# Splitting the shared expert's weights into fp16 halves across stage 0 and the start of stage 1

A Trainium2 kernel in raw Bass, reviewed for correctness before it was run.

## The reference

~~~python
import numpy as np
import jax
import jax.numpy as jnp
def _softmax(x, axis=-1):
    return jax.nn.softmax(x, axis=axis)
def _gelu(x):
    return jax.nn.gelu(x, approximate=True)
def _silu(x):
    return jax.nn.silu(x)
def _sigmoid(x):
    return jax.nn.sigmoid(x)
def _layernorm(x, axis=-1, eps=1e-05):
    m = jnp.mean(x, axis=axis, keepdims=True)
    v = jnp.var(x, axis=axis, keepdims=True)
    return (x - m) / jnp.sqrt(v + eps)
def _scatter_add(tgt, idx, src, axis=0):
    return tgt.at[idx].add(src)
def _segment_sum(src, seg, n):
    return jax.ops.segment_sum(src, seg, n)
kernel_name = 'mk_recurrent_d1_jaxref_r4_894da2'
def setup_inputs(seed: int=0):
    np.random.seed(seed)
    _w = jnp.asarray
    def _L0_attn_setup():
        import jax, jax.numpy as jnp
        import numpy as np
        HIDDEN = 512
        KEY = 512
        EPS = 1e-05
        key = jax.random.key(seed)
        k1, k2, k3 = jax.random.split(key, 3)
        B, S = (4, 512)
        x = jax.random.normal(k1, (B, S, HIDDEN), dtype=jnp.float32)
        bq = 1.0 / np.sqrt(HIDDEN)
        qkv = jax.random.uniform(k2, (HIDDEN, KEY * 3), minval=-bq, maxval=bq, dtype=jnp.float32)
        bo = 1.0 / np.sqrt(KEY)
        o_proj = jax.random.uniform(k3, (KEY, HIDDEN), minval=-bo, maxval=bo, dtype=jnp.float32)
        gamma = jnp.ones((HIDDEN,), dtype=jnp.float32)
        beta = jnp.zeros((HIDDEN,), dtype=jnp.float32)
        return {'x': x, 'qkv': qkv, 'o_proj': o_proj, 'gamma': gamma, 'beta': beta}
    _L0_attn_in = _L0_attn_setup()
    def _L0_ffn_setup():
        import jax, jax.numpy as jnp
        import numpy as np
        from jax import lax
        E = 8
        K = 2
        D = 512
        H = 352
        NS = 2
        B, T = (2, 512)
        EPS = 1e-20
        HS = H * NS
        def _silu(v):
            return v * jax.nn.sigmoid(v)
        key = jax.random.key(seed)
        ks = jax.random.split(key, 8)
        s = 0.02
        return {'x': jax.random.normal(ks[0], (B, T, D), jnp.float32), 'router_w': jax.random.normal(ks[1], (E, D), jnp.float32) * 0.006, 'wg': jax.random.normal(ks[2], (E, D, H), jnp.float32) * s, 'wu': jax.random.normal(ks[3], (E, D, H), jnp.float32) * s, 'wd': jax.random.normal(ks[4], (E, H, D), jnp.float32) * s, 'sg': jax.random.normal(ks[5], (D, HS), jnp.float32) * s, 'su': jax.random.normal(ks[6], (D, HS), jnp.float32) * s, 'sd': jax.random.normal(ks[7], (HS, D), jnp.float32) * s}
    _L0_ffn_in = _L0_ffn_setup()
    _d = {'L0_attn_x': _L0_attn_in['x'], 'L0_attn_qkv': _L0_attn_in['qkv'], 'L0_attn_o_proj': _L0_attn_in['o_proj'], 'L0_attn_gamma': _L0_attn_in['gamma'], 'L0_attn_beta': _L0_attn_in['beta'], 'L0_ffn_router_w': _L0_ffn_in['router_w'], 'L0_ffn_wg': _L0_ffn_in['wg'], 'L0_ffn_wu': _L0_ffn_in['wu'], 'L0_ffn_wd': _L0_ffn_in['wd'], 'L0_ffn_sg': _L0_ffn_in['sg'], 'L0_ffn_su': _L0_ffn_in['su'], 'L0_ffn_sd': _L0_ffn_in['sd']}
    _x0 = _d['L0_attn_x']
    _d['L0_attn_x'] = jax.random.normal(jax.random.fold_in(jax.random.key(seed), 1), (4, 1024, 512), dtype=_x0.dtype)
    del _x0
    return _d
def reference(L0_attn_x, L0_attn_qkv, L0_attn_o_proj, L0_attn_gamma, L0_attn_beta, L0_ffn_router_w, L0_ffn_wg, L0_ffn_wu, L0_ffn_wd, L0_ffn_sg, L0_ffn_su, L0_ffn_sd):
    def _L0_attn_ref(x, qkv, o_proj, gamma, beta):
        import jax, jax.numpy as jnp
        import numpy as np
        HIDDEN = 512
        KEY = 512
        EPS = 1e-05
        residual = x
        mu = jnp.mean(x, axis=-1, keepdims=True)
        var = jnp.mean((x - mu) ** 2, axis=-1, keepdims=True)
        x_norm = (x - mu) / jnp.sqrt(var + EPS) * gamma + beta
        q = x_norm @ qkv[:, :KEY]
        k = x_norm @ qkv[:, KEY:2 * KEY]
        v = x_norm @ qkv[:, 2 * KEY:]
        scale = 1.0 / jnp.sqrt(jnp.float32(KEY))
        scores = jnp.einsum('bsk,btk->bst', q, k) * scale
        S_len = x.shape[1]
        causal = jnp.tril(jnp.ones((S_len, S_len), dtype=bool))
        scores = jnp.where(causal[None], scores, -jnp.inf)
        attn = jax.nn.softmax(scores, axis=-1)
        out = attn @ v
        out = out @ o_proj
        return out + residual
    def _L0_ffn_ref(x, router_w, wg, wu, wd, sg, su, sd):
        import jax, jax.numpy as jnp
        import numpy as np
        from jax import lax
        E = 8
        K = 2
        D = 512
        H = 352
        NS = 2
        B, T = (2, 512)
        EPS = 1e-20
        HS = H * NS
        def _silu(v):
            return v * jax.nn.sigmoid(v)
        b, t, d = x.shape
        xf = x.reshape(b * t, d)
        n = xf.shape[0]
        gates = jax.nn.softmax(xf @ router_w.T, axis=-1)
        topv, topi = lax.top_k(gates, K)
        masked = jnp.zeros_like(gates).at[jnp.arange(n)[:, None], topi].set(topv)
        masked = masked / (masked.sum(axis=-1, keepdims=True) + EPS)
        def step(acc, p):
            wg_e, wu_e, wd_e, g_e = p
            y = _silu(xf @ wg_e) * (xf @ wu_e) @ wd_e
            return (acc + y * g_e[:, None], None)
        routed, _ = lax.scan(step, jnp.zeros_like(xf), (wg, wu, wd, masked.T))
        shared = _silu(xf @ sg) * (xf @ su) @ sd
        return (routed + shared).reshape(b, t, d)
    x = L0_attn_x
    xn = _layernorm(x, axis=-1)
    s = _L0_attn_ref(xn, L0_attn_qkv, L0_attn_o_proj, L0_attn_gamma, L0_attn_beta)
    g = _silu(_L0_ffn_ref(xn, L0_ffn_router_w, L0_ffn_wg, L0_ffn_wu, L0_ffn_wd, L0_ffn_sg, L0_ffn_su, L0_ffn_sd))
    x = x + s * g
    return x
_drawn_inputs = setup_inputs
def setup_inputs(seed=0):
    import zlib
    import numpy as np
    out = dict(_drawn_inputs(seed))
    spreads = {'L0_attn_gamma': (1.0, 0.6), 'L0_attn_beta': (0.0, 0.8)}
    factors = {'L0_attn_qkv': 8.0,
     'L0_attn_o_proj': 8.0,
     'L0_ffn_router_w': 4.543,
     'L0_ffn_wg': 3.986,
     'L0_ffn_wu': 3.902,
     'L0_ffn_wd': 3.905}
    for name, (base, spread) in spreads.items():
        noise = np.random.default_rng([zlib.crc32(name.encode()), seed]).standard_normal(out[name].shape)
        drawn = base * np.exp(spread * noise) if base else spread * noise
        out[name] = jnp.asarray(drawn.astype(out[name].dtype))
    for name, factor in factors.items():
        out[name] = (out[name] * factor).astype(out[name].dtype)
    return out
~~~

## The kernel before

This version passed the check below.

Parts that the change does not touch are left out, as marked.

~~~python
from contextlib import ExitStack
import concourse.bass as bass
from concourse import mybir
F32, F16 = mybir.dt.float32, mybir.dt.float16
I32, U32 = mybir.dt.int32, mybir.dt.uint32
ALU = mybir.AluOpType
ACT = mybir.ActivationFunctionType
AX = mybir.AxisListType.X
P = 128
S_XN = 64.0
S_W = 256.0
S_H = 16.0
S_QKVO = 64.0
S_FOLD = 16.0
S_X2 = 16.0
S_Q = 4.0
LN_P = 6.931471805599453
EPS_LN = 1e-5
EPS_GATE = 1e-20
def mixture_attention_kernel(nc, x, qkv, o_proj, gamma, beta, router_w, wg, wu, wd, sg, su, sd, out):
    B, S, D = x.shape
    E, _, H = wg.shape
    N = B * S
    KC = D // P
    NT = N // P
    HC = -(-H // P)
    HP = HC * P
    HR = H - (HC - 1) * P
    NS = sg.shape[1] // H
    SLOT_TILES = 2 * NT + E - 1
    X_FLAT = x.rearrange("b s d -> (b s) d")
    OUT_FLAT = out.rearrange("b s d -> (b s) d")
    xn_rows = nc.dram_tensor("xn_rows", [N, D], F32, kind="Internal").ap()
    shared_rows = nc.dram_tensor("shared_rows", [N, D], F32, kind="Internal").ap()
    slot_rows = nc.dram_tensor("slot_rows", [SLOT_TILES * P, D], F32, kind="Internal").ap()
    folded = nc.dram_tensor("folded", [P, 2 * KC * 2 * D], F16, kind="Internal").ap()
    with ExitStack() as ctx:
        def sb(name, shape, dt):
            return ctx.enter_context(nc.sbuf_tensor(name, shape, dt))
        def sem(name):
            return ctx.enter_context(nc.semaphore(name))
        def wait(eng, s, value):
            if not (isinstance(value, int) and value <= 0):
                eng.wait_ge(s, value)
        def wait_apart(eng, s, value, settled, settled_at):
            if not isinstance(value, int):
                value = eng.to_reg(value)
            eng.wait_ge(settled, settled_at)
            eng.wait_ge(s, value)
        wide = [ctx.enter_context(nc.psum_tensor(f"pair{i}", [P, 1024], F32)) for i in range(2)]
        banks = [wide[i // 2][:, (i % 2) * 512:(i % 2 + 1) * 512] for i in range(4)]
        banks += [ctx.enter_context(nc.psum_tensor(f"bank{i}", [P, 512], F32)) for i in range(4, 8)]
# ... lines 53 to 70 left out
        arena = sb("arena", [P, 100 * 1024], F16)
        def carve(at, shape, dt):
            n = 1
            for s in shape:
# ... lines 75 to 84 left out
            return v, at + size
        w_in, end = carve(0, [E, KC, 2, 2 * H], F16)
        w_down, end = carve(end, [E, HC, 2, D], F16)
        routed_end = end
        shared_in, end = carve(end, [NS, KC, 2, 2 * H], F16)
        shared_down, end = carve(end, [NS, HC, 2, D], F16)
        xb = []
        for _ in range(4):
            v_, end = carve(end, [D], F32)
            xb.append(v_)
        work_at = end
        x_loaded = [sem(f"x_loaded{r}") for r in range(4)]
        fold_stored = sem("fold_stored")
        stats_step = sem("stats_step")
        var_ready = sem("var_ready")
        seed_ready = sem("seed_ready")
        root_step = sem("root_step")
        rstd_kept = sem("rstd_kept")
        xn_ready = sem("xn_ready")
        half_set = sem("half_set")
        def seed(pool, t, u):
            pool.wait_ge(var_ready, t + 1)
            pool.tensor_tensor(root_seed[:, u:u + 1], var_eps[:, u:u + 1], minus_half[:, :],
                               ALU.pow).then_inc(seed_ready, 1)
        def stats(dve, t, r, e):
            u = r % 2
            dve.wait_ge(x_loaded[r], (e + 1) * 16)
            nc.vector.bn_stats(moments[:, u, :], xb[r]).then_inc(stats_step, 1)
            wait_apart(dve, stats_step, 3 * t + 1, half_set, 1)
            nc.vector.bn_aggr(mean_var[:, u, :], moments[:, u, :]).then_inc(stats_step, 1)
            dve.wait_ge(stats_step, 3 * t + 2)
            nc.vector.tensor_scalar(var_eps[:, u:u + 1], mean_var[:, u, 1:2], EPS_LN, None, ALU.add
                            ).then_inc(var_ready, 1)
            nc.vector.tensor_copy(mean[:, bass.ds(t, 1)], mean_var[:, u, 0:1]).then_inc(stats_step, 1)
        def normalise(dve, t, r):
            u = r % 2
            s = root_seed[:, u:u + 1]
            dve.wait_ge(seed_ready, t + 1)
            nc.vector.scalar_tensor_tensor(root[:, 0:1], s, s, var_eps[:, u:u + 1], ALU.mult, ALU.mult
                                   ).then_inc(root_step, 1)
            dve.wait_ge(root_step, 3 * t + 1)
            nc.vector.tensor_scalar(root[:, 1:2], root[:, 0:1], -0.5, 1.5, ALU.mult, ALU.add).then_inc(root_step, 1)
            dve.wait_ge(root_step, 3 * t + 2)
            nc.vector.scalar_tensor_tensor(root[:, 2:3], root[:, 1:2], S_XN, s, ALU.mult, ALU.mult
                                   ).then_inc(root_step, 1)
            nc.vector.tensor_tensor(rstd[:, bass.ds(t, 1)], root[:, 1:2], s, ALU.mult).then_inc(rstd_kept, 1)
            dve.wait_ge(root_step, 3 * t + 3)
            nc.vector.tensor_scalar(xb[r], xb[r], mean_var[:, u, 0:1], root[:, 2:3], ALU.subtract, ALU.mult
                            ).then_inc(xn_ready, 1)
        PARTS = ((0, 0), (0, 1), (1, 0))
        def stage0():
            w_qkv, at = carve(0, [KC, 3 * D], F32)
            w_o, at = carve(at, [KC, D], F32)
            turned, at = carve(at, [3, KC, 2, D], F16)
            o_split, at = carve(at, [KC, 2, D], F16)
            fold, at = carve(at, [2, KC, 2, D], F16)
            raw_gate, at = carve(at, [KC, NS * H], F32)
            raw_up, at = carve(at, [KC, NS * H], F32)
            raw_down, at = carve(at, [NS, HC, D], F32)
            rw, at = carve(at, [D], F32)
            affine, at = carve(at, [P], F32)
            assert at <= routed_end
            ident_zeroed = sem("ident_zeroed")
            ident_ready = sem("ident_ready")
            qkv_loaded = [sem(f"qkv_loaded{m}") for m in range(3)]
            o_loaded = sem("o_loaded")
            small_loaded = sem("small_loaded")
            shared_loaded = [sem(f"shared_w_loaded{m}") for m in range(3)]
            pads_zeroed = sem("pads_zeroed")
            small_turned = sem("small_turned")
            affine_ready = sem("affine_ready")
            rw_hi = sem("rw_hi")
            rw_lo = sem("rw_lo")
            group_done = sem("fold_group_done")
            hi_done = sem("fold_hi_done")
            lo_done = sem("fold_lo_done")
            shared_hi = sem("shared_w_hi")
            shared_lo = sem("shared_w_lo")
            groups = ([("turn", m, n) for m in range(2) for n in range(KC)]
                      + [("product", 0, k) for k in range(KC // 2)] + [("turn", 2, n) for n in range(KC)]
                      + [("product", 0, k) for k in range(KC // 2, KC - 1)] + [("split", 0, n) for n in range(KC)]
                      + [("product", 0, KC - 1)] + [("product", 1, k) for k in range(KC)])
            GROUPS = len(groups)
            in_banks = [g for g in range(GROUPS) if groups[g][0] != "split"]
            def group_target(g):
                kind, m, n = groups[g]
                if kind == "turn":
                    return turned[:, m, n], S_QKVO
                if kind == "split":
                    return o_split[:, n], S_QKVO
                return fold[:, m, n], S_FOLD / (S_QKVO * S_QKVO)
            def group_source(g):
                if groups[g][0] == "split":
                    return w_o[:, groups[g][2], :]
                return banks[in_banks.index(g) % 7][:, :]
            def splits_after(g):
                n = g - (GROUPS - KC - 1)
                return range(2 * n, 2 * n + 2) if 0 <= n < KC else ()
            splits = []
            for b in range(NS):
                for m, raw in enumerate((raw_gate, raw_up)):
                    splits.append((m, raw[:, :, b * H:(b + 1) * H],
                                   lambda part, b=b, m=m: shared_in[:, b, :, part, m * H:(m + 1) * H]))
            for b in range(NS):
                splits.append((2, raw_down[:, b, 0:HC - 1, :], lambda part, b=b: shared_down[:, b, 0:HC - 1, part, :]))
                splits.append((2, raw_down[0:HR, b, HC - 1, :], lambda part, b=b: shared_down[0:HR, b, HC - 1, part, :]))
            DOWN_LOADS = 2 * NS
            def shared_wait(eng, m):
                eng.wait_ge(shared_loaded[m], 16 * (DOWN_LOADS if m == 2 else 1))
            with nc.Block() as block:
                @block.sync
                def _(sp):
                    q_rows = qkv.rearrange("(c p) n -> p c n", p=P)
                    for m in range(3):
                        cols = slice(m * D, (m + 1) * D)
                        sp.dma_start(w_qkv[:, :, cols], q_rows[:, :, cols]).then_inc(qkv_loaded[m], 16)
                    sp.dma_start(w_o, o_proj.rearrange("(c p) n -> p c n", p=P)).then_inc(o_loaded, 16)
                    for r in range(3):
                        sp.dma_start(xb[r], X_FLAT[r * P:(r + 1) * P, :]).then_inc(x_loaded[r], 16)
                    sp.dma_start(raw_gate, sg.rearrange("(c p) n -> p c n", p=P)).then_inc(shared_loaded[0], 16)
                    sp.dma_start(raw_up, su.rearrange("(c p) n -> p c n", p=P)).then_inc(shared_loaded[1], 16)
                    for b in range(NS):
                        rows, whole = sd[b * H:(b + 1) * H, :], (HC - 1) * P
                        sp.dma_start(raw_down[:, b, 0:HC - 1, :], rows[0:whole, :].rearrange("(c p) n -> p c n", p=P)
                                     ).then_inc(shared_loaded[2], 16)
                        sp.dma_start(raw_down[0:HR, b, HC - 1, :], rows[whole:H, :]).then_inc(shared_loaded[2], 16)
                    for m in range(2):
                        sp.wait_ge(lo_done, GROUPS - (1 - m) * KC)
# ... lines 213 to 215 left out
                def _(pool):
# ... lines 217 to 220 left out
                    if HR < P:
                        pool.wait_ge(ident_ready, 1)
                        pool.memset(shared_down[HR:P, :, HC - 1], 0.0).then_inc(pads_zeroed, 1)
                        pool.wait_ge(pads_zeroed, 1)
                    pool.memset(minus_half[:, :], -0.5).then_inc(half_set, 1)
# ... lines 226 to 229 left out
                def _(pe):
                    pe.wait_ge(ident_ready, 1)
                    for turn, g in enumerate(in_banks):
# ... lines 233 to 236 left out
                        if kind == "turn":
                            if n == 0:
                                pe.wait_ge(qkv_loaded[m], 16)
                            for k in range(KC):
                                last = pe.transpose(bank[:, k * P:(k + 1) * P],
                                                    w_qkv[:, k, m * D + n * P:m * D + (n + 1) * P], ident[:, :])
                        else:
                            if n == 0:
                                pe.wait_ge(lo_done, g if m == 0 else g - 1)
                            left = turned[:, 0 if m == 0 else 2]
                            right = turned[:, 1] if m == 0 else o_split
                            for c in range(KC):
                                for i, (a, b) in enumerate(PARTS):
                                    last = pe.matmul(bank[:, :], left[:, c, a, n * P:(n + 1) * P], right[:, c, b, :],
                                                     start=(c == 0 and i == 0), stop=(c == KC - 1 and i == 2))
                        last.then_inc(group_done, 1)
                    pe.wait_ge(small_loaded, 48)
                    for c in range(KC):
                        pe.transpose(banks[7][:, c * E:(c + 1) * E], rw[0:E, c * P:(c + 1) * P], ident[0:E, 0:E])
                    pe.transpose(banks[7][:, KC * E:KC * E + 2 * KC], affine[0:2 * KC, :],
                                 ident[0:2 * KC, 0:2 * KC]).then_inc(small_turned, 1)
                @block.scalar
                def _(act):
                    act.dma_start(rw[0:E, :], router_w).then_inc(small_loaded, 16)
                    act.dma_start(affine[0:KC, :], gamma.rearrange("(c p) -> c p", p=P)).then_inc(small_loaded, 16)
                    act.dma_start(affine[KC:2 * KC, :], beta.rearrange("(c p) -> c p", p=P)).then_inc(small_loaded, 16)
                    def split_hi(n):
                        m, src, target = splits[n]
                        shared_wait(act, m)
                        nc.scalar.activation(target(0), src, ACT.Copy, scale=S_W).then_inc(shared_hi, 1)
                    for g in range(GROUPS):
                        if groups[g][0] == "split":
                            act.wait_ge(o_loaded, 16)
                        else:
                            act.wait_ge(group_done, in_banks.index(g) + 1)
                        to, scale = group_target(g)
                        nc.scalar.activation(to[:, 0, :], group_source(g), ACT.Copy, scale=scale).then_inc(hi_done, 1)
                        for n in splits_after(g):
                            split_hi(n)
                    act.wait_ge(small_turned, 1)
                    nc.scalar.activation(rw_split[:, :, 0, :], banks[7][:, 0:KC * E].rearrange(
                        "p (c e) -> p c e", c=KC), ACT.Copy, scale=S_W).then_inc(rw_hi, 1)
                    nc.scalar.activation(affine_s[:, :, :], banks[7][:, KC * E:KC * E + 2 * KC].rearrange(
                        "p (a c) -> p a c", a=2), ACT.Copy, scale=S_X2).then_inc(affine_ready, 1)
                @block.vector
                def _(dve):
                    def split_lo(n):
                        m, src, target = splits[n]
                        shared_wait(dve, m)
                        dve.wait_ge(shared_hi, n + 1)
                        nc.vector.scalar_tensor_tensor(target(1), src, S_W, target(0), ALU.mult, ALU.subtract
                                                       ).then_inc(shared_lo, 1)
                    for g in range(GROUPS):
                        if groups[g][0] == "split":
                            dve.wait_ge(o_loaded, 16)
                        dve.wait_ge(hi_done, g + 1)
                        to, scale = group_target(g)
                        nc.vector.scalar_tensor_tensor(to[:, 1, :], group_source(g), scale, to[:, 0, :],
                                                       ALU.mult, ALU.subtract).then_inc(lo_done, 1)
                        for n in splits_after(g):
                            split_lo(n)
                        if g == GROUPS - KC:
                            stats(dve, 0, 0, 0)
                            stats(dve, 1, 1, 0)
                        if g == GROUPS - KC + 1:
                            normalise(dve, 0, 0)
                    dve.wait_ge(rw_hi, 1)
                    dve.wait_ge(affine_ready, 1)
                    nc.vector.scalar_tensor_tensor(
                        rw_split[:, :, 1, :], banks[7][:, 0:KC * E].rearrange("p (c e) -> p c e", c=KC), S_W,
                        rw_split[:, :, 0, :], ALU.mult, ALU.subtract).then_inc(rw_lo, 1)
        def turn_rows(pe, rows, bank, chunks):
            for c in range(chunks):
                last = pe.transpose(bank[:, c * P:(c + 1) * P], rows[:, c * P:(c + 1) * P], ident[:, :])
            return last
        def gate_up(pe, xt, weights, g_bank, u_bank):
            for c in range(KC):
                for i, (a, b) in enumerate(PARTS):
                    for bank, col in ((g_bank, 0), (u_bank, H)):
                        last = pe.matmul(bank[:, 0:H], xt[:, a, c, :], weights(c, b, col),
                                         start=(c == 0 and i == 0), stop=(c == KC - 1 and i == 2))
            return last
        def down(pe, ht, weights, bank, start, stop):
# ... lines 320 to 326 left out
        UNIT_SCALE = 1.0 / (S_XN * S_W)
        H_SCALE = S_H / (S_XN * S_W)
        Y_SCALE = 1.0 / (S_H * S_W)
        def stage1():
# ... lines 331 to 364 left out
            down_lo = sem("down_lo")
            def over_tiles(eng, tile):
                for r in range(4):
                    tile(r, r, 0, False)
# ... lines 369 to 379 left out
            def down_rows(r):
                return P if r < HC - 1 else HR
            def w_in_part(e, r, part):
                return w_in[:, bass.ds(e, 1), r, part, :].rearrange("p e n -> p (e n)")
            def w_down_part(e, r, part):
                return w_down[0:down_rows(r), bass.ds(e, 1), r, part, :].rearrange("p e n -> p (e n)")
            with nc.Block() as block:
                @block.sync
                def _(sp):
# ... lines 389 to 396 left out
                    def load_weights(t, r, e):
# ... lines 398 to 403 left out
                        if r < HC:
                            wait(sp, down_lo, 3 * e + r - 1 if r else 3 * e)
                            rows = down_rows(r)
                            sp.dma_start(down_stage[u][0:rows, :],
# ... lines 408 to 428 left out
                def _(pool):
                    pool.memset(sbuf[0][:, H:HP], 0.0).then_inc(pads, 1)
                    pool.memset(sbuf[1][:, H:HP], 0.0).then_inc(pads, 1)
                    if HR < P:
                        pool.wait_ge(pads, 2)
                        pool.memset(w_down[HR:P, :, HC - 1], 0.0).then_inc(down_padded, 1)
                        pool.wait_ge(down_padded, 1)
                    with pool.Fori(1, NT // 2) as i:
# ... lines 437 to 439 left out
                def _(pe):
# ... lines 441 to 456 left out
                    def unit_turn(n, b):
                        pe.wait_ge(h_ready, n + 1)
                        wait(pe, ht_lo, n)
                        turn_rows(pe, sbuf[b], ht_bank, HC).then_inc(h_turned, 1)
                    def unit_down(n, t, b):
                        pe.wait_ge(ht_lo, n + 1)
                        if b == 0:
                            wait(pe, y_ready, t)
                        down(pe, ht[b], lambda c, s: shared_down[:, b, c, s, :], y_bank,
                             b == 0, b == 1).then_inc(y_done, 1)
                    pe.wait_ge(pads, 2)
                    tile_turn(0, 0)
                    def tile(t, r, e, last):
                        router(t, r % 2)
                        for b in range(2):
                            n = 2 * t + b
                            if b == 1 and not last:
                                tile_turn(t + 1, (r + 1) % 4)
                            unit_in(n, r % 2, b)
                            if not early(n, 1):
                                unit_turn(n - 1, 1 - b)
                            if not early(n, 2):
                                unit_down(n - 2, t - 1, b)
                    over_tiles(pe, tile)
                    unit_turn(2 * NT - 1, 1)
                    unit_down(2 * NT - 2, NT - 1, 0)
                    unit_down(2 * NT - 1, NT - 1, 1)
                @block.scalar
                def _(act):
                    def x_high(t, u):
                        act.wait_ge(x_turned, t + 1)
                        wait(act, gu_done, 2 * t - 2)
                        nc.scalar.copy(xt[u][:, 0], chunked(xt_bank, KC)).then_inc(xt_hi, 1)
                    def silu(n, b):
                        act.wait_ge(gu_done, n + 1)
                        wait(act, h_turned, n - 1)
                        nc.scalar.activation(sbuf[b][:, 0:H], g_banks[b][:, 0:H], ACT.Silu,
                                             scale=UNIT_SCALE).then_inc(silu_done, 1)
                    def h_high(n, b):
                        act.wait_ge(h_turned, n + 1)
                        wait(act, y_done, n - 1)
                        nc.scalar.copy(ht[b][:, 0], chunked(ht_bank, HC)).then_inc(ht_hi, 1)
                    def in_high(t, r, e):
                        act.wait_ge(in_loaded[r % 2], (2 * e + r // 2 + 1) * 32)
                        nc.scalar.activation(w_in_part(e, r, 0), in_stage[r % 2], ACT.Copy, scale=S_W).then_inc(in_hi, 1)
                    def down_high(r, e):
                        act.wait_ge(down_loaded[r % 2], (2 * e + r // 2 + 1 if r % 2 == 0 else e + 1) * 16)
                        nc.scalar.activation(w_down_part(e, r, 0), down_stage[r % 2][0:down_rows(r), :], ACT.Copy,
                                             scale=S_W).then_inc(down_hi, 1)
                    def y_copy(t):
                        act.wait_ge(y_done, 2 * t + 2)
                        wait(act, y_stored, t * 16)
                        nc.scalar.activation(y_out, y_bank[:, :], ACT.Copy, scale=Y_SCALE).then_inc(y_ready, 1)
                    x_high(0, 0)
                    def tile(t, r, e, last):
                        silu(2 * t, 0)
                        if not early(t, 1):
                            h_high(2 * t - 1, 1)
                        in_high(t, r, e)
                        if not last:
                            x_high(t + 1, (r + 1) % 2)
                        silu(2 * t + 1, 1)
                        h_high(2 * t, 0)
                        if r < HC:
                            down_high(r, e)
                        if not early(t, 1):
                            y_copy(t - 1)
# ... lines 524 to 526 left out
                    y_copy(NT - 1)
                @block.vector
                def _(dve):
                    v = nc.vector
                    def x_low(t, u):
                        dve.wait_ge(xt_hi, t + 1)
# ... lines 533 to 538 left out
                    def h_low(n, b):
                        dve.wait_ge(ht_hi, n + 1)
                        v.tensor_tensor(ht[b][:, 1], chunked(ht_bank, HC), ht[b][:, 0], ALU.subtract
                                        ).then_inc(ht_lo, 1)
                    def in_low(t, r, e):
                        dve.wait_ge(in_hi, t + 1)
                        v.scalar_tensor_tensor(w_in_part(e, r, 1), in_stage[r % 2], S_W, w_in_part(e, r, 0),
                                               ALU.mult, ALU.subtract).then_inc(in_lo, 1)
                    def down_low(r, e):
                        dve.wait_ge(down_hi, 3 * e + r + 1)
                        v.scalar_tensor_tensor(w_down_part(e, r, 1), down_stage[r % 2][0:down_rows(r), :], S_W,
                                               w_down_part(e, r, 0), ALU.mult, ALU.subtract).then_inc(down_lo, 1)
                    def keep_logits(t):
                        dve.wait_ge(logits_done, t + 1)
                        v.tensor_copy(logits[:, bass.ds(t, 1), :].rearrange("p t e -> p (t e)"),
                                      logit_bank[:, 0:E]).then_inc(logits_kept, 1)
                    x_low(0, 0)
                    def tile(t, r, e, last):
                        if not late(t, 1):
                            normalise(dve, t + 1, (r + 1) % 4)
                        if not late(t, 2):
                            stats(dve, *ahead(t, r, e, 2))
                        hidden(2 * t, 0)
                        if not early(t, 1):
                            h_low(2 * t - 1, 1)
                        keep_logits(t)
                        in_low(t, r, e)
                        if not last:
                            x_low(t + 1, (r + 1) % 2)
                        hidden(2 * t + 1, 1)
                        h_low(2 * t, 0)
                        if r < HC:
                            down_low(r, e)
                    over_tiles(dve, tile)
                    h_low(2 * NT - 1, 1)
        def stage2():
# ... lines 575 to 580 left out
            W = SLOT_TILES
# ... lines 582 to 622 left out
            with nc.Block() as block:
# ... lines 624 to 649 left out
                CONSTS = 9
                @block.scalar
                def _(act):
                    act.wait_ge(exp_asked, 1)
                    nc.scalar.activation(pe_x, rest, ACT.Exp, scale=UNIT_SCALE).then_inc(exp_done, 1)
                    act.wait_ge(exp_asked, 2)
                    nc.scalar.activation(e2, g2, ACT.Exp, scale=UNIT_SCALE).then_inc(exp_done, 1)
                @block.tensor
                def _(pe):
# ... lines 659 to 672 left out
                def _(dve):
# ... lines 674 to 695 left out
                    v.tensor_tensor(both16, pick[0], pick[1], ALU.add).then_inc(picks_ready, 1)
                    v.tensor_tensor(rest, logits[:, :, :], over_experts(top[0]), ALU.subtract).then_inc(exp_asked, 1)
                    v.tensor_tensor(g2, top[1], top[0], ALU.subtract).then_inc(exp_asked, 1)
                    dve.wait_ge(ranks_done, 1)
                    by_expert = count_bank[:, 0:NT * E].rearrange("p (t e) -> p e t", e=E)
# ... lines 701 to 758 left out
        def stage3():
# ... lines 760 to 769 left out
            T = SLOT_TILES
# ... lines 771 to 786 left out
            def early(j, n):
                return isinstance(j, int) and j < n
            def over_slots(eng, tile, peeled, done=0):
                for j in range(done, peeled):
                    tile(j, j % 2, j // 2, False)
# ... lines 792 to 795 left out
            with nc.Block() as block:
# ... lines 797 to 823 left out
                def _(pe):
# ... lines 825 to 836 left out
                    def unit_turn(j, u):
                        pe.wait_ge(h_ready, j + 1)
                        wait(pe, ht_lo, j)
                        turn_rows(pe, bufs["s", u], ht_bank, HC).then_inc(h_turned, 1)
                    def unit_down(j, u):
                        e = pe.value_load(expert_of[0:1, bass.ds(j, 1)], min_val=0, max_val=E - 1)
# ... lines 843 to 861 left out
                def _(act):
# ... lines 863 to 866 left out
                    def h_high(j, u):
                        act.wait_ge(h_turned, j + 1)
                        wait(act, y_done, j - 1)
                        nc.scalar.copy(bufs["ht", u][:, 0], chunked(ht_bank, HC)).then_inc(ht_hi, 1)
                    def y_copy(j, u, k):
                        act.wait_ge(y_done, j + 1)
                        wait(act, y_stored[u], k * 16)
                        nc.scalar.activation(bufs["y", u], y_bank[u][:, :], ACT.Copy, scale=Y_SCALE).then_inc(y_ready, 1)
                    def slot_tile(j, u, k, last):
                        if not last:
# ... lines 877 to 881 left out
                        nc.scalar.activation(bufs["s", u][:, 0:H], g_banks[u][:, 0:H], ACT.Silu,
                                             scale=UNIT_SCALE).then_inc(silu_done, 1)
                        if not early(j, 1):
                            h_high(j - 1, 1 - u)
# ... lines 886 to 891 left out
                def _(dve):
                    v = nc.vector
                    def x_low(j, u):
                        dve.wait_ge(xt_hi, j + 1)
                        v.tensor_tensor(bufs["xt", u][:, 1], chunked(xt_bank, KC), bufs["xt", u][:, 0],
                                        ALU.subtract).then_inc(xt_lo, 1)
                    def h_low(j, u):
                        dve.wait_ge(ht_hi, j + 1)
                        v.tensor_tensor(bufs["ht", u][:, 1], chunked(ht_bank, HC), bufs["ht", u][:, 0],
                                        ALU.subtract).then_inc(ht_lo, 1)
                    def slot_tile(j, u, k, last):
                        if not last:
# ... lines 904 to 912 left out
        def stage4():
            QT = S // P
            ORDER = list(range(1, QT, 2)) + list(range(QT - 2, -1, -2))
            HALF = 512
            TH = HALF // P
            NH = S // HALF
            XG = NH * KC
            QG = NH * KC
            PG = QG + QT
            BEGIN_GROUP, END_GROUP = {3: 0, 6: 1, 9: 2, 12: 3, 15: 4}, {5: 0, 8: 1, 11: 2, 14: 3}
            BEGIN_STEP, END_STEP = {2: 5, 3: 6, 4: 7}, {1: 4, 3: 5, 4: 6, 5: 7}
# ... lines 924 to 949 left out
            Q_SCALE = S_Q / (S_FOLD * S_X2)
            SOFT = 1.0 / (S_Q * S_X2 * float(D) ** 0.5)
# ... lines 952 to 989 left out
            def turn_groups(t):
                return sum(-(-(tile_of(s) + 1) // 4) for s in range(t))
            def proj_target(g_, part):
                if g_ < QG:
                    h, ch = g_ // KC, g_ % KC
# ... lines 995 to 998 left out
            with nc.Block() as block:
# ... lines 1000 to 1088 left out
                def _(pe):
# ... lines 1090 to 1099 left out
                    def project(b, g_):
                        if g_ == 0:
                            pe.wait_ge(x2_lo, b * XG + (KC if b == 0 else XG))
                        if g_ == KC and b == 0:
                            pe.wait_ge(x2_lo, XG)
# ... lines 1105 to 1185 left out
                def _(act):
# ... lines 1187 to 1194 left out
                    def proj_high(b, g_):
                        act.wait_ge(proj_done, b * PG + g_ + 1)
                        nc.scalar.activation(proj_target(g_, 0), proj_bank(g_)[:, :], ACT.Copy,
                                             scale=Q_SCALE).then_inc(proj_hi, 1)
                    def probs(t):
                        u = t % 2
                        w = (tile_of(t) + 1) * P
                        act.wait_ge(bias_ready, t + 1)
                        wait(act, p_turned, turn_groups(t - 1) if t > 0 else 0)
                        wait(act, inv_ready, t - 3)
                        nc.scalar.activation(c["p", u][:, 0:w], wide[u][:, 0:w], ACT.Exp, bias=c["bias", u],
                                             scale=SOFT, accum_out=sums[:, t % 4:t % 4 + 1]).then_inc(exp_done, 1)
                    def pt_high(t):
                        i = tile_of(t)
# ... lines 1209 to 1214 left out
                    def begin(t):
                        u = t % 2
                        for n in range(2):
                            act.wait_ge(y_loaded[n][u], (t // 2 + 1) * 16)
                            nc.scalar.activation(c[f"y{n}", u], c[f"y{n}", u], ACT.Copy,
                                                 scale=gate[:, n, place(t):place(t) + 1]).then_inc(y_gated, 1)
                    def end(t):
                        u = t % 2
                        act.wait_ge(f_ready, t + 1)
                        wait(act, g_made, t - 1)
                        nc.scalar.activation(c["th", u], c["f", u], ACT.Tanh, scale=0.5).then_inc(tanh_done, 1)
                    def normal(t):
                        u, p = t % 2, place(t)
# ... lines 1228 to 1265 left out
                def _(dve):
                    v = nc.vector
                    def x2_normal(b, h):
                        dve.wait_ge(x2_loaded[h], (b + 1) * 16)
                        for j in range(TH):
                            t = b * QT + h * TH + j
                            v.tensor_scalar(x2[h][:, j, :], x2[h][:, j, :], mean[:, t:t + 1], rstd2[:, t:t + 1],
                                            ALU.subtract, ALU.mult).then_inc(x2_ready, 1)
                    def x2_low(b, k):
                        h, ch = k // KC, k % KC
# ... lines 1276 to 1280 left out
                        v.tensor_tensor(x2t[b % 2][:, 1, ch, cols], x2f[k % 2], x2t[b % 2][:, 0, ch, cols],
                                        ALU.subtract).then_inc(x2_lo, 1)
                    def proj_low(b, g_):
                        dve.wait_ge(proj_hi, b * PG + g_ + 1)
                        v.scalar_tensor_tensor(proj_target(g_, 1), proj_bank(g_)[:, :], Q_SCALE, proj_target(g_, 0),
                                               ALU.mult, ALU.subtract).then_inc(proj_lo, 1)
                    def soften(t):
                        i, u = tile_of(t), t % 2
# ... lines 1289 to 1295 left out
                    def pt_low(t):
                        i = tile_of(t)
                        for n, first in enumerate(range(0, i + 1, 4)):
# ... lines 1299 to 1301 left out
                            v.tensor_tensor(pt[:, 1, first:first + k], chunked(turn_banks[group % 2], k),
                                            pt[:, 0, first:first + k], ALU.subtract).then_inc(pt_lo, 1)
                    def end(t):
                        dve.wait_ge(tanh_done, t + 1)
# ... lines 1306 to 1361 left out
_INS = ['L0_attn_x', 'L0_attn_qkv', 'L0_attn_o_proj', 'L0_attn_gamma', 'L0_attn_beta', 'L0_ffn_router_w',
        'L0_ffn_wg', 'L0_ffn_wu', 'L0_ffn_wd', 'L0_ffn_sg', 'L0_ffn_su', 'L0_ffn_sd']
_OUTS = [((4, 1024, 512), 'float32')]
def kernel(**inputs):
# ... lines 1366 to 1371 left out
    for name in _INS:
        a = _np.ascontiguousarray(inputs[name])
        arrays[f"in_{name}_dram"] = a
        args.append(nc.dram_tensor(f"in_{name}_dram", a.shape, _mybir.dt.from_np(a.dtype), kind="ExternalInput").ap())
    for i, (shape, dtype) in enumerate(_OUTS):
        dt = _mybir.dt.from_np(_np.dtype(dtype))
        args.append(nc.dram_tensor(f"out_{i}_dram", shape, dt, kind="ExternalOutput").ap())
# ... lines 1379 to 1383 left out
~~~

## The change

The change shortens stage 0 by moving part of the shared-weight preparation out of it. The four gate and up splits stay in stage 0, now one per fold group. The four down-projection splits move to the start of stage 1, behind the first `x_high`/`x_low`, where ScalarE and VectorE would otherwise have slack. The raw staging buffers, their semaphores and the split helpers move to the enclosing scope, and TensorE waits for all eight splits before its first `unit_down`.

~~~diff
--- before.py
+++ after.py
@@ -101,8 +101,35 @@
         root_step = sem("root_step")
         rstd_kept = sem("rstd_kept")
         xn_ready = sem("xn_ready")
         half_set = sem("half_set")
+        raw_at = 80 * 1024
+        raw_gate, raw_end = carve(raw_at, [KC, NS * H], F32)
+        raw_up, raw_end = carve(raw_end, [KC, NS * H], F32)
+        raw_down, raw_end = carve(raw_end, [NS, HC, D], F32)
+        shared_loaded = [sem(f"shared_w_loaded{m}") for m in range(3)]
+        shared_hi = sem("shared_w_hi")
+        shared_lo = sem("shared_w_lo")
+        splits = []
+        for b in range(NS):
+            for m, raw in enumerate((raw_gate, raw_up)):
+                splits.append((m, raw[:, :, b * H:(b + 1) * H],
+                               lambda part, b=b, m=m: shared_in[:, b, :, part, m * H:(m + 1) * H]))
+        for b in range(NS):
+            splits.append((2, raw_down[:, b, 0:HC - 1, :], lambda part, b=b: shared_down[:, b, 0:HC - 1, part, :]))
+            splits.append((2, raw_down[0:HR, b, HC - 1, :], lambda part, b=b: shared_down[0:HR, b, HC - 1, part, :]))
+        DOWN_LOADS = 2 * NS
+        def shared_wait(eng, m):
+            eng.wait_ge(shared_loaded[m], 16 * (DOWN_LOADS if m == 2 else 1))
+        def split_hi(act, n):
+            m, src, target = splits[n]
+            shared_wait(act, m)
+            nc.scalar.activation(target(0), src, ACT.Copy, scale=S_W).then_inc(shared_hi, 1)
+        def split_lo(dve, n):
+            m, src, target = splits[n]
+            dve.wait_ge(shared_hi, n + 1)
+            nc.vector.scalar_tensor_tensor(target(1), src, S_W, target(0), ALU.mult, ALU.subtract
+                                           ).then_inc(shared_lo, 1)
         def seed(pool, t, u):
             pool.wait_ge(var_ready, t + 1)
             pool.tensor_tensor(root_seed[:, u:u + 1], var_eps[:, u:u + 1], minus_half[:, :],
                                ALU.pow).then_inc(seed_ready, 1)
@@ -137,30 +164,25 @@
             w_o, at = carve(at, [KC, D], F32)
             turned, at = carve(at, [3, KC, 2, D], F16)
             o_split, at = carve(at, [KC, 2, D], F16)
             fold, at = carve(at, [2, KC, 2, D], F16)
-            raw_gate, at = carve(at, [KC, NS * H], F32)
-            raw_up, at = carve(at, [KC, NS * H], F32)
-            raw_down, at = carve(at, [NS, HC, D], F32)
-            rw, at = carve(at, [D], F32)
+            assert at <= raw_at
+            rw, at = carve(raw_end, [D], F32)
             affine, at = carve(at, [P], F32)
             assert at <= routed_end
             ident_zeroed = sem("ident_zeroed")
             ident_ready = sem("ident_ready")
             qkv_loaded = [sem(f"qkv_loaded{m}") for m in range(3)]
             o_loaded = sem("o_loaded")
             small_loaded = sem("small_loaded")
-            shared_loaded = [sem(f"shared_w_loaded{m}") for m in range(3)]
             pads_zeroed = sem("pads_zeroed")
             small_turned = sem("small_turned")
             affine_ready = sem("affine_ready")
             rw_hi = sem("rw_hi")
             rw_lo = sem("rw_lo")
             group_done = sem("fold_group_done")
             hi_done = sem("fold_hi_done")
             lo_done = sem("fold_lo_done")
-            shared_hi = sem("shared_w_hi")
-            shared_lo = sem("shared_w_lo")
             groups = ([("turn", m, n) for m in range(2) for n in range(KC)]
                       + [("product", 0, k) for k in range(KC // 2)] + [("turn", 2, n) for n in range(KC)]
                       + [("product", 0, k) for k in range(KC // 2, KC - 1)] + [("split", 0, n) for n in range(KC)]
                       + [("product", 0, KC - 1)] + [("product", 1, k) for k in range(KC)])
@@ -178,20 +200,9 @@
                     return w_o[:, groups[g][2], :]
                 return banks[in_banks.index(g) % 7][:, :]
             def splits_after(g):
                 n = g - (GROUPS - KC - 1)
-                return range(2 * n, 2 * n + 2) if 0 <= n < KC else ()
-            splits = []
-            for b in range(NS):
-                for m, raw in enumerate((raw_gate, raw_up)):
-                    splits.append((m, raw[:, :, b * H:(b + 1) * H],
-                                   lambda part, b=b, m=m: shared_in[:, b, :, part, m * H:(m + 1) * H]))
-            for b in range(NS):
-                splits.append((2, raw_down[:, b, 0:HC - 1, :], lambda part, b=b: shared_down[:, b, 0:HC - 1, part, :]))
-                splits.append((2, raw_down[0:HR, b, HC - 1, :], lambda part, b=b: shared_down[0:HR, b, HC - 1, part, :]))
-            DOWN_LOADS = 2 * NS
-            def shared_wait(eng, m):
-                eng.wait_ge(shared_loaded[m], 16 * (DOWN_LOADS if m == 2 else 1))
+                return (n,) if 0 <= n < 2 * NS else ()
             with nc.Block() as block:
                 @block.sync
                 def _(sp):
                     q_rows = qkv.rearrange("(c p) n -> p c n", p=P)
@@ -259,43 +270,33 @@
                 def _(act):
                     act.dma_start(rw[0:E, :], router_w).then_inc(small_loaded, 16)
                     act.dma_start(affine[0:KC, :], gamma.rearrange("(c p) -> c p", p=P)).then_inc(small_loaded, 16)
                     act.dma_start(affine[KC:2 * KC, :], beta.rearrange("(c p) -> c p", p=P)).then_inc(small_loaded, 16)
-                    def split_hi(n):
-                        m, src, target = splits[n]
-                        shared_wait(act, m)
-                        nc.scalar.activation(target(0), src, ACT.Copy, scale=S_W).then_inc(shared_hi, 1)
                     for g in range(GROUPS):
                         if groups[g][0] == "split":
                             act.wait_ge(o_loaded, 16)
                         else:
                             act.wait_ge(group_done, in_banks.index(g) + 1)
                         to, scale = group_target(g)
                         nc.scalar.activation(to[:, 0, :], group_source(g), ACT.Copy, scale=scale).then_inc(hi_done, 1)
                         for n in splits_after(g):
-                            split_hi(n)
+                            split_hi(act, n)
                     act.wait_ge(small_turned, 1)
                     nc.scalar.activation(rw_split[:, :, 0, :], banks[7][:, 0:KC * E].rearrange(
                         "p (c e) -> p c e", c=KC), ACT.Copy, scale=S_W).then_inc(rw_hi, 1)
                     nc.scalar.activation(affine_s[:, :, :], banks[7][:, KC * E:KC * E + 2 * KC].rearrange(
                         "p (a c) -> p a c", a=2), ACT.Copy, scale=S_X2).then_inc(affine_ready, 1)
                 @block.vector
                 def _(dve):
-                    def split_lo(n):
-                        m, src, target = splits[n]
-                        shared_wait(dve, m)
-                        dve.wait_ge(shared_hi, n + 1)
-                        nc.vector.scalar_tensor_tensor(target(1), src, S_W, target(0), ALU.mult, ALU.subtract
-                                                       ).then_inc(shared_lo, 1)
                     for g in range(GROUPS):
                         if groups[g][0] == "split":
                             dve.wait_ge(o_loaded, 16)
                         dve.wait_ge(hi_done, g + 1)
                         to, scale = group_target(g)
                         nc.vector.scalar_tensor_tensor(to[:, 1, :], group_source(g), scale, to[:, 0, :],
                                                        ALU.mult, ALU.subtract).then_inc(lo_done, 1)
                         for n in splits_after(g):
-                            split_lo(n)
+                            split_lo(dve, n)
                         if g == GROUPS - KC:
                             stats(dve, 0, 0, 0)
                             stats(dve, 1, 1, 0)
                         if g == GROUPS - KC + 1:
@@ -475,8 +476,10 @@
                             unit_in(n, r % 2, b)
                             if not early(n, 1):
                                 unit_turn(n - 1, 1 - b)
                             if not early(n, 2):
+                                if isinstance(n, int) and n == 2:
+                                    pe.wait_ge(shared_lo, len(splits))
                                 unit_down(n - 2, t - 1, b)
                     over_tiles(pe, tile)
                     unit_turn(2 * NT - 1, 1)
                     unit_down(2 * NT - 2, NT - 1, 0)
@@ -507,8 +510,10 @@
                         act.wait_ge(y_done, 2 * t + 2)
                         wait(act, y_stored, t * 16)
                         nc.scalar.activation(y_out, y_bank[:, :], ACT.Copy, scale=Y_SCALE).then_inc(y_ready, 1)
                     x_high(0, 0)
+                    for n in range(2 * NS, len(splits)):
+                        split_hi(act, n)
                     def tile(t, r, e, last):
                         silu(2 * t, 0)
                         if not early(t, 1):
                             h_high(2 * t - 1, 1)
@@ -552,8 +557,10 @@
                         dve.wait_ge(logits_done, t + 1)
                         v.tensor_copy(logits[:, bass.ds(t, 1), :].rearrange("p t e -> p (t e)"),
                                       logit_bank[:, 0:E]).then_inc(logits_kept, 1)
                     x_low(0, 0)
+                    for n in range(2 * NS, len(splits)):
+                        split_lo(dve, n)
                     def tile(t, r, e, last):
                         if not late(t, 1):
                             normalise(dve, t + 1, (r + 1) % 4)
                         if not late(t, 2):
~~~

## The check

The check is the build for the chip, then a run in the instruction-level simulator with its race detector on. The run must end, and the outputs must be finite and agree with the reference within bounds. The ways it can end:

A. it passes
B. a data race: two accesses to the same memory (SBUF, PSUM or DRAM) that nothing orders, a PSUM bank conflict among them
C. a semaphore race: a wait that different increments can meet, or an increment or clear that is not ordered with a wait and can change what the wait sees
D. deadlock or hang: instructions wait on each other for ever, whether the build finds the cycle, the simulator stops, or the run times out
E. NaN or inf turns up in an output or on the way
F. wrong values: finite, but they differ from the reference by more than the check allows
G. a read of memory that was never written or still holds another tile's data, or an access out of bounds
H. the build refuses the kernel: no space, an operand or instruction that the hardware rules do not allow, or a check of the builder such as low-precision accumulation
I. the chip stops the program with an error

## The review, before the run

**Placement of the raw buffers.** Taking `carve` offsets as bytes, the stage 0 buffers are:
- `w_qkv` 24576, `w_o` 8192, `turned` 24576, `o_split` 8192 and `fold` 16384, which end at 81920.
- `raw_at = 80 * 1024` is the same number, so `assert at <= raw_at` holds exactly.
- `raw_gate` is 81920–93184, `raw_up` 93184–104448, `raw_down` 104448–116736.
- `rw` and `affine` end at 119296, below `routed_end` = 139264.

The raw buffers sit where they sat before, but `raw_down` now has to stay live into stage 1.

**What stage 1 puts on those bytes.** `w_in` is 0–90112 and `w_down` is 90112–139264, at 6144 bytes per expert and 2048 per chunk. `raw_down` therefore overlaps `w_down` of experts 2, 3 and 4.

- **`down_high`/`down_low`, experts 2 to 4.** These run from tile 8 on. ACT issued its own splits earlier, and DVE's `split_lo` calls wait for them through `shared_hi`. DVE's `split_lo` calls precede its `hidden` calls, whose results feed PE and then ACT. This is ordered.
- **`w_in` expert 7 over `raw_gate`.** Splits 0–3 finish in stage 0, so this is safe.
- **Pool's pad memset.** - **Pool's pad memset.** The third memset that Pool issues in stage 1 is `pool.memset(w_down[HR:P, :, HC - 1], 0.0)`, which covers partitions 96–127, every expert, chunk 2, both halves.
  - Expert 2 chunk 2 is 102400 + 4096 = 106496–108544. That is `raw_down` b=0, c=1.
  - Expert 3 chunk 2 is 112640–114688. That is `raw_down` b=1, c=1.
  - Both chunks hold live data on all 128 partitions, and splits 4 and 6 read them through `raw_down[:, b, 0:HC - 1, :]`.

**What orders the memset against the splits.** Pool waits only `pool.wait_ge(pads, 2)`, which its own two earlier memsets satisfy. It waits on neither `shared_hi` nor `shared_lo`.

ACT reaches `split_hi(act, 4)` after `x_high(0, 0)`, which needs `x_turned` and, through PE, `pads` 2. The `pads` increments come before the w_down memset. `down_padded` is waited on by Pool alone, and ACT and DVE wait for no later Pool event before the splits. So Pool writes while ACT and DVE read the same bytes, with no edge either way.

The DMA that fills `raw_down` is also exposed. No engine in the shown stage 0 code now waits for `shared_loaded[2]`, so the stage boundary alone does not show that the load landed before the memset. Before the change, the stage 0 splits consumed `raw_down` ahead of that boundary.

If the memset lands first, rows 224–255 of each shared half of `sd` become zero, so values would be wrong as well. The race detector should speak first.

**Checked and found safe.**
- Split counts: 4 gate/up and 4 down, so `len(splits)` = 8. `GROUPS` = 24, and `splits_after` gives n = 0..3 at g = 19..22. Stage 1 runs n = 4..7.
- `shared_hi` and `shared_lo` each have one incrementing engine and reach 8. DVE's dropped `shared_wait` is covered through ACT's wait and `shared_hi`.
- `shared_loaded[2]` gets four DMAs of 16, and the wait is for 64, the full count.
- PE's `shared_lo` wait runs in the peeled trip t=1, b=0, where `n` is the Python integer 2. That is before the first `unit_down`. `unit_in` reads only `shared_in`, finished in stage 0.
- Deadlock: ACT's splits wait only on loads, and DVE's only on ACT. There is no cycle.
- `shared_down` pads are zeroed in stage 0. Split 5 and split 7 write only rows 0:HR there.
- Dtypes, scales and access shapes of the splits are unchanged, and no PSUM bank is touched by the move.

**Least trust:** the lifetime of `raw_down` against Pool's `w_down` pad memset.

A 4%, B 88%, C 1%, D 1%, E 0.5%, F 3%, G 1%, H 1%, I 0.5%

Forecast: B.

## The result

The version failed with a data race.

~~~text
RaceCondition: Single-core race (core 0)
WRITE(arena) without proper synchronization with prior op WRITE(arena) that updates shared_w_loaded2 to 16, but this WRITE only waited on shared_w_loaded2 >= 0. The prior op is SDMA packets on HWDGE queue of SP (qSPDynamicHW) engines 0,1,2,3,4,5,6,7,8,9,10,11,12,13,14,15 (#9 on engine 0).
Prior Instruction I-61 :  SP DMACopy out=[dt.float32@arena_set+26112:[[51200, 128], [512, 2], [1, 512]]] in=[dt.float32@in_L0_ffn_sd_dram_set:[[512, 128], [65536, 2], [1, 512]]] queue=qSPDynamicHW mode=Copy oob_is_err=True cce_op=AluOpType.bypass single_packet=False ant_dge_precooked=True  update:S[shared_w_loaded2]+=16
Current Instruction I-671 :  PL Memset wait:S[stage1_pads]>=2 out=[dt.float16@arena_set+9877504:[[102400, 32], [3072, 8], [1, 1024]]] mode=Const constant=0  update:S[down_padded]++1
~~~

## The repair

A later version passed the same check. Against the failing version:

~~~diff
--- before.py
+++ after.py
@@ -426,18 +426,19 @@
                     sp.wait_ge(y_stored, NT * 16)
                     for r in range(4):
                         sp.wait_ge(xn_stored[r], NT // 4 * 16)
                 @block.gpsimd
                 def _(pool):
                     pool.memset(sbuf[0][:, H:HP], 0.0).then_inc(pads, 1)
                     pool.memset(sbuf[1][:, H:HP], 0.0).then_inc(pads, 1)
                     if HR < P:
                         pool.wait_ge(pads, 2)
+                        pool.wait_ge(shared_lo, len(splits))
                         pool.memset(w_down[HR:P, :, HC - 1], 0.0).then_inc(down_padded, 1)
                         pool.wait_ge(down_padded, 1)
                     with pool.Fori(1, NT // 2) as i:
                         seed(pool, 2 * i, 0)
                         seed(pool, 2 * i + 1, 1)
                 @block.tensor
                 def _(pe):
                     def tile_turn(t, r):
                         pe.wait_ge(xn_ready, t + 1)
~~~

## Why

**The fault.** The change moves the last reads of `raw_down` from stage 0 into stage 1, while its bytes are reused in stage 1 for `w_down`. In stage 1 Pool clears the padding rows of `w_down` behind a wait that says nothing about `raw_down`:

`pool.wait_ge(pads, 2)`
`pool.memset(w_down[HR:P, :, HC - 1], 0.0).then_inc(down_padded, 1)`

Before the change, stage 0 ran all eight splits: `return range(2 * n, 2 * n + 2) if 0 <= n < KC else ()`. ACT waited there for all four down loads. After it, `return (n,) if 0 <= n < 2 * NS else ()` leaves only the gate and up splits in stage 0. Splits 4 to 7 and their wait on `shared_loaded[2]` now run in stage 1, on engines other than Pool.

**The arithmetic of the message.** An arena row is 102400 fp16 elements, or 204800 bytes.
- I-61 writes at fp32 offset 26112, which is byte 104448, the start of `raw_down`. It writes two chunks of 2048 bytes on 128 partitions, so it covers 104448–108544. It is the first `raw_down` load, b = 0.
- I-671 starts at fp16 offset 9877504. That is 96 rows of 102400 plus 47104, so partition 96 and byte 94208. This is `w_down` (90112) plus two chunks (4096).
- The memset steps 3072 elements, 6144 bytes per expert, and writes 2048 bytes each time. For expert 2 that is 94208 + 2 × 6144 = 106496, up to 108544.

That last range is exactly chunk 1 of I-61, on partitions 96–127. Expert 3 gives 112640–114688, chunk 1 of b = 1. The memset waits for `stage1_pads` at 2, and its own two earlier memsets supply that count. The checker therefore credits Pool with `shared_w_loaded2 >= 0` and reports two unordered writes.

The same memset is equally unordered against the stage 1 reads of chunk 1 by `split_hi` and `split_lo`. The tool stopped at the load, so it does not list those pairs.

**The repair.** It adds one line before the memset: `pool.wait_ge(shared_lo, len(splits))`. DVE raises `shared_lo` once per split, so 8 means that every DVE read is done. Each of those waited on `dve.wait_ge(shared_hi, n + 1)`, so the ACT reads are done too. Before split 4, ACT waited for `shared_loaded[2]` at 16 × 4 = 64, the full count of the four loads. One wait thus orders the memset behind the loads and behind both readers. The bytes still overlap, but the accesses are now ordered, so this does not merely quiet the checker.

It closes no cycle. On ACT and DVE the moved splits stand before the first `tile` and after `x_high(0, 0)` and `x_low(0, 0)`. Those need the two small `sbuf` memsets, which Pool issues before the new wait. The version with this line passed the check, and the repair has no other line.

**Not settled.** The message names the load as the prior operation, but it does not say in which order the splits and the memset would have taken effect in the failing run, nor whether its output would have been wrong. What the added wait costs Pool's later `seed` work is not shown.

## On a chip

It can do harm on a chip: a memset that lands between the load and a split turns rows 224–255 of a shared half of `sd` into zeros, with nothing to stop it (not run). This rests on the code's byte ranges and on the Trainium skill's "Trainium Architecture — The Big Picture", which says that the engines run independently and that unsynchronised access to the same memory is a real hazard.

## The review in hindsight

The forecast was right in letter and place. The deciding step was to lay stage 1's `w_down` over the raw buffers byte by byte: "Expert 2 chunk 2 is 102400 + 4096 = 106496–108544. That is `raw_down` b=0, c=1." It then asked what Pool waits for, and found only `pool.wait_ge(pads, 2)`.

The review put the ACT and DVE reads first and called the load "also exposed". The tool named the load, by way of `shared_loaded[2]`, the semaphore the review had picked out as no longer waited for in the shown stage 0 code.

One real gap is that harm was worked out for a single order. "If the memset lands first, rows 224–255 of each shared half of `sd` become zero" holds only when the load has already landed. If the load landed after the memset, the `w_down` padding of experts 2 and 3 would instead hold raw fp32 bits, and the review does not mention that.

## What to carry to other kernels

When work moves to a later stage, the buffers it reads live longer: list every write of the later stage that covers the same bytes, padding memsets included, and compute the ranges with their strides. Moving a consumer also moves its semaphore wait, so a DMA load that the old place had covered may no longer be ordered for the engine that reuses the memory. Before relying on one wait on a reader's final increment, check that this reader itself waited for every other reader's increments, as DVE here waits on `shared_hi`, and that the chain goes back to the load's full count.
